# A change to a kernel

A Trainium2 kernel in raw Bass. Each change is traced through the code before it is run; then its result is given, and at the end why.

## The kernel

This version passes the check below. Parts that the changes do not touch are left out, as marked.

~~~python
from contextlib import ExitStack, contextmanager
import concourse.bass as bass
from concourse import mybir
F32 = mybir.dt.float32
F16 = mybir.dt.float16
I32 = mybir.dt.int32
U32 = mybir.dt.uint32
ALU = mybir.AluOpType
ACT = mybir.ActivationFunctionType
AX = mybir.AxisListType
P = 128
B = 4
T = 512
D = 256
C = D // P
TB = 128
NBLK = T // TB
NT = B * TB
E = 8
R = 8
# ... lines 21 to 23 left out
NEW = NE1 + 2
HW = 2 * H1
RU = 1024
RS = 4
UPS = 4
GATES = 4 * D
GC = GATES // P
S = 64.0
# ... lines 32 to 43 left out
RES_UNITS = [(a, min(RU, 1536 - a), S / 2) for a in range(0, 1536, RU)] + \
            [(a, min(RU, RES_COLS - a), S) for a in range(1536, RES_COLS, RU)]
NFACT = 6
F_UNITS = NFACT * C * 2
SETUP_UNITS = F_UNITS + len(RES_UNITS)
# ... lines 49 to 51 left out
TMPW = [("w1_0", C * D), ("w1_3", C * D), ("base0", C * D), ("base_down", C * D), ("base_upT", C * D), ("WhhT", C * D),
# ... lines 53 to 61 left out
TO, NTMP = offsets(TMPW)
# ... lines 63 to 80 left out
DB, AB = 4, 2
assert all(n % DB == 0 for n in SIZE["d"]) and all(n % AB == 0 for n in SIZE["a"])
# ... lines 83 to 112 left out
class Slots:
    def __init__(self, eng, step, block, always=None):
        self.eng, self.step, self.block, self.always = eng, step, block, always
        self.dyn, self.s = 0, 0
    def __call__(self):
        if self.step is not None:
            self.step(self.block, self.dyn, self.s)
        if self.always is not None:
            self.always()
        self.s += 1
    @contextmanager
    def repeat(self, lo, hi, width):
        start = self.s
        with self.eng.Fori(lo, hi) as r:
            self.dyn, self.s = r * width, start - lo * width
            yield r
        self.dyn, self.s = 0, start + (hi - lo) * width
    def bare(self, n):
        if self.step is not None:
            if n > 1:
                with self.repeat(0, n // 2, 2):
                    self()
                    self()
# ... lines 136 to 143 stand in the diff
    with ExitStack() as ctx:
        def sb(name, shape, dt=F32):
            return ctx.enter_context(nc.sbuf_tensor(name, shape, dt))
        def sem(name):
            return ctx.enter_context(nc.semaphore(name))
        WH, WL = sb("WH", [P, RES_COLS], F16), sb("WL", [P, RES_COLS], F16)
        EW = [[sb(f"EW{h}{i}", [P, 2 * HW], F16) for i in range(2)] for h in range(2)]
        GH = [sb(f"GH{i}", [P, M1 * NT], F16) for i in range(2)]
        GL = [sb(f"GL{i}", [P, M1 * NT], F16) for i in range(2)]
        RAW = [t[:, :].bitcast(F32)[:, h * RU:(h + 1) * RU] for t in (GH[0], GL[0]) for h in range(2)]
# ... lines 154 to 160 stand in the diff
        GAIN = sb("GAIN", [P, NEW * UPS])
        PG = sb("PG", [P, UPS])
        DWH = sb("DWH", [P, 3 * C * B * D], F16)
        DWL = sb("DWL", [P, 3 * C * B * D], F16)
        XP = sb("XP", [P, TB * GC * 2 * B], F16)
# ... lines 166 to 170 left out
        RES = sb("RES", [P, B * D])
# ... lines 172 to 174 left out
        TT = [sb(f"TT{i}", [P, NT]) for i in range(2)]
# ... lines 176 to 198 left out
        GE = sb("GE", [P, NE1 * B])
        GCUR = [sb(f"GCUR{i}", [P, B]) for i in range(2)]
        SM = sb("SM", [P, 64])
        ST = sb("ST", [P, 64])
        PW = sb("PW", [P, 8])
# ... lines 204 to 210 stand in the diff
        TG = sb("TG", [P, (GC + C) * B])
        WK = sb("WK", [P, 2 * C * B])
        DC = sb("DC", [P, C * B])
        TC = sb("TC", [P, C * B])
        HF = [sb(f"HF{i}", [P, C * B]) for i in range(2)]
        H16 = [sb(f"H16{i}", [P, C * 2 * B], F16) for i in range(2)]
        DP = [ctx.enter_context(nc.psum_tensor(f"DP{i}", [P, 512], F32)) for i in range(DB)]
        AP_ = [ctx.enter_context(nc.psum_tensor(f"AP{i}", [P, 512], F32)) for i in range(AB)]
        GP = [ctx.enter_context(nc.psum_tensor(f"GP{i}", [P, 512], F32)) for i in range(2)]
        s_const = sem("s_const")
        s_tmpw = sem("s_tmpw")
        s_idx = sem("s_idx")
        s_gen = sem("s_gen")
        raw_in = [sem(f"raw_in{i}") for i in range(RS)]
        raw_free = sem("raw_free")
# ... lines 226 to 228 left out
        split_out = [sem(f"split_out{i}") for i in range(RS)]
# ... lines 230 to 232 left out
        f_fill, f_evac, f_out, f_in, f_bias = (sem(n) for n in ("f_fill", "f_evac", "f_out", "f_in", "f_bias"))
        dw_fill, dw_sum, dw_hi, dw_lo = sem("dw_fill"), sem("dw_sum"), sem("dw_hi"), sem("dw_lo")
# ... lines 235 to 254 left out
        V, A_, PE, G = nc.vector, nc.scalar, nc.tensor, nc.gpsimd
# ... lines 256 to 260 left out
        def tmp(name, n, i=0):
            return TMP[:, TO[name] + i:TO[name] + i + n]
# ... lines 263 to 267 left out
        def ew(half, par, at, n):
            t = EW[half][par]
            return t[:, at:at + n], t[:, HW + at:HW + at + n]
        def dwp(which, b, c, at, n):
            o = ((which * B + b) * C + c) * D + at
            return DWH[:, o:o + n], DWL[:, o:o + n]
        def dbank(stage, i):
            return DP[place(stage, i)[1] % DB]
# ... lines 276 to 278 left out
            return t[:, start:start + n] if isinstance(start, int) else t[:, bass.ds(start, n)]
        def xp_pair(half):
            v = XP[:, :].rearrange("p (s q b) -> p b s q", q=2 * GC, b=B)
            return v[:, :, half * (TB // 2):(half + 1) * (TB // 2), :]
# ... lines 283 to 288 stand in the diff
            for dst, src in ((COL[:, :], a["cols"]), (ROW[:, :], a["rows"]), (RB[:, :], a["rb"]), (B1[:, :], a["b1"]),
                             (GAIN[:, :], a["gain"]), (CENT[:, :], a["tmpw"][:, TO["cent"]:TO["cent"] + C * E])):
                sp.dma_start(dst, src).then_inc(s_const, 16)
            sp.dma_start(LNX[:, :], a["cond"]).then_inc(s_const, 16)
# ... lines 293 to 309 stand in the diff
            for u in range(UPS):
                load(n + u, (n + u) % RS, a["stream"][0, :, u * RU:(u + 1) * RU], RU)
            with sp.Fori(1, NEW) as q:
                for u in range(UPS):
                    load(q * UPS + (n + u), (n + u) % RS,
                         a["stream"][bass.ds(q, 1), :, u * RU:(u + 1) * RU].squeeze(0), RU)
                    store(u, split[bass.ds(q - 1, 1), u // 2].squeeze(0))
            for u in range(UPS):
                sp.wait_ge(raw_free, n + NEW * UPS + u + 1)
                store(u, split[NEW - 1, u // 2])
            for u in range(UPS):
                sp.wait_ge(split_out[u], 16 * NEW)
            def half_set(e, half, par):
                src = split[e, half] if isinstance(e, int) else split[bass.ds(e, 1), half].squeeze(0)
                sp.dma_start(EW[half][par][:, :], src).then_inc(w_in[half][par], 16)
# ... lines 325 to 327 left out
            def sets(k, last):
                with sp.Fori(0, NE1 // 2) as p:
                    for j in range(2):
                        e = 2 * p + j
                        sp.wait_ge(a_fill, base("a", k, "C") + e * M1 + M1)
                        half_set(e + 2, 0, j)
                        sp.wait_ge(d_fill, base("d", k, "C") + e * B + (PLACE["d", "down"][1] + B))
                        half_set(e + 2, 1, j)
                if not last:
                    for par, stage, i in ((0, "exp2", 15), (1, "hid3", 23)):
                        sp.wait_ge(d_fill, d_count(k, stage, i))
                        half_set(par, 0, par)
                        half_set(par, 1, par)
            with sp.Fori(1, NBLK - 1) as k:
# ... lines 342 to 344 left out
            for half in range(2):
                for par in range(2):
                    sp.wait_ge(w_in[half][par], 16 * NBLK * (NEW // 2))
            sp.wait_ge(st_out, 16 * NBLK * B)
        @block.gpsimd
        def _(g):
            g.sem_inc(l_copy, 2)
            g.dma_start(RX[:, :].rearrange("p (b c) -> p b c", b=B),
                        a["x"][:, 0:TB, :].rearrange("b p c -> p b c")).then_inc(x_in, 16)
# ... lines 354 to 361 left out
            G.affine_select(out=IDH[:, :], in_=IDH[:, :], compare_op=ALU.not_equal, fill=1.0, base=0,
                            pattern=[[-1, P]], channel_multiplier=1).then_inc(s_gen, 1)
            g.wait_ge(s_ln, 1)
            G.tensor_tensor(SM[0:B, 2:3], SM[0:B, 1:2], PW[0:B, 0:1], ALU.pow).then_inc(s_lnp, 1)
# ... lines 366 to 379 stand in the diff
                if isinstance(dyn, int) and not isinstance(k, int):
                    g.sem_inc(s_mark, 1)
                h = HT[:, :].rearrange("p (q s) -> p q s", s=TB)
                h = h[:, :, s:s + 1] if isinstance(dyn, int) else h[:, :, bass.ds(dyn + s, 1)]
                G.tensor_copy(h, HF[s % 2][:, :].rearrange("p (q o) -> p q o", o=1)).then_inc(l_copy, 1)
            def load_x(k):
                g.wait_ge(r_row, base("rrow", k, "X"))
                g.sem_inc(s_mark, 1)
                src = a["x"][:, TB:2 * TB, :] if isinstance(k, int) else a["x"][:, bass.ds(k * TB + TB, TB), :]
                g.dma_start(RX[:, :].rearrange("p (b c) -> p b c", b=B), src.rearrange("b p c -> p b c")).then_inc(x_in, 16)
            def c_part(k, slot):
# ... lines 391 to 401 left out
                for j in range(B):
# ... lines 403 to 405 left out
                    dst = out[j, (k - 1) * TB:k * TB, :] if isinstance(k, int) else out[j, bass.ds((k - 1) * TB, TB), :]
                    g.dma_start(dst, RES[:, j * D:(j + 1) * D]).then_inc(st_out, 16)
            load_x(0)
            Slots(g, step, 0).bare(TB)
            with g.Fori(1, NBLK - 1) as k:
                load_x(k)
                slot = Slots(g, step, k)
                c_part(k, slot)
                slot.bare(TB - C_SLOTS)
            slot = Slots(g, step, NBLK - 1)
            c_part(NBLK - 1, slot)
            slot.bare(TB - C_SLOTS)
            c_part(NBLK, Slots(g, None, NBLK))
        @block.scalar
        def _(act):
            act.wait_ge(s_const, 16 * 9)
            act.wait_ge(s_lnT, 1)
            for c in range(C):
                A_.activation(HC[:, c * B:(c + 1) * B], DP[0][:, c * B:(c + 1) * B], ACT.Identity,
                              scale=col("g0", 1, c), bias=col("be0", 1, c)).then_inc(s_ae, 1)
                A_.activation(HC[:, (C + c) * B:(C + c + 1) * B], DP[0][:, c * B:(c + 1) * B], ACT.Identity,
                              scale=col("g3", 1, c), bias=col("be3", 1, c)).then_inc(s_ae, 1)
            act.wait_ge(s_hc, 1)
            for w in range(2):
                for m in range(C):
# ... lines 431 to 450 stand in the diff
                n = steps(k, dyn, s)
                act.wait_ge(l_pre, n)
                A_.activation(TG[:, 0:GC * B], PRE[:, :], ACT.Tanh, scale=1.0 / 128).then_inc(l_tg, 1)
                act.wait_ge(l_d, n)
                A_.activation(TC[:, :], DC[:, :], ACT.Tanh, scale=0.5).then_inc(l_tc, 1)
            def d_hi(k, stage, i, dst, scale=1.0):
                act.wait_ge(d_fill, d_count(k, stage, i))
                A_.activation(dst, dbank(stage, i)[:, :], ACT.Copy, scale=scale).then_inc(dh, 1)
            def a_split(fills, lows, frees, par, evac, hi_dst, view=None):
                act.wait_ge(a_fill, fills)
                act.wait_ge(al, lows)
                evac(TT[par])
                act.wait_ge(a_free, frees)
                A_.activation(hi_dst, TT[par][:, :] if view is None else view(TT[par]), ACT.Copy).then_inc(ah, 1)
            def split_a(k, stage, i, evac, hi_dst, view=None):
                a_split(a_count(k, stage, i), a_count(k, stage, i), a_count(k, stage, i, AB), i % 2, evac, hi_dst, view)
            def xp_half(k, half, ms):
                for m in ms:
                    def evac(t, m=m):
                        A_.activation(t[:, 0:NT // 2], abank(f"xp{half}", m)[:, 0:NT // 2], ACT.Identity,
                                      scale=2.0 if m >= 6 else 1.0, bias=LB0[:, m:m + 1]).then_inc(a_free, 1)
                    split_a(k, f"xp{half}", m, evac, xp_pair(half)[:, :, :, 2 * m],
                            lambda t: t[:, 0:NT // 2].rearrange("p (b s) -> p b s", b=B))
            def up(k, e, par, m):
                def evac(t):
                    A_.activation(t[:, :], abank("up", m)[:, :], ACT.Gelu, scale=IS,
# ... lines 477 to 480 left out
                a_split(n + 1, n + 1, n + 1 + AB, m % 2, evac, GH[par][:, m * NT:(m + 1) * NT])
            def a_part(k, slot):
                slot()
                for c in range(C):
                    d_hi(k, "xT", c, QH[:, c * NT:(c + 1) * NT])
                for m in range(C):
                    slot()
                    d_hi(k, "y0T", m, ZH[:, m * NT:(m + 1) * NT], IS)
                act.wait_ge(g_diff, plus(k, "diff", "A", 1))
                A_.activation(SM[:, 36:40], SM[:, 32:36], ACT.Tanh, scale=0.5).then_inc(g_tanh, 1)
                slot()
                slot()
                for j in range(B):
                    if j % 2 == 0:
                        slot()
                    d_hi(k, "h0T", j, KH[:, j * 512:(j + 1) * 512])
                slot()
                slot()
                for c in range(C):
                    d_hi(k, "x1T", c, QH[:, c * NT:(c + 1) * NT])
                for m in range(0, GC, 4):
                    slot()
                    xp_half(k, 0, range(m, m + 4))
            def c_part(k, slot, x):
                act.wait_ge(g_diff, plus(k, "diff", "C", 1))
                A_.activation(SC[:, 0:B * E], L[:, 0:B * E], ACT.Tanh, scale=0.5).then_inc(g_tanh, 1)
                for j in range(B):
                    act.wait_ge(d_fill, d_count(k, "uT", j))
                    A_.activation(JUNK[:, j * D:(j + 1) * D], dbank("uT", j)[:, 0:D], ACT.Square, scale=0.5,
# ... lines 510 to 533 left out
                for m in range(C):
# ... lines 535 to 538 left out
                    def evac(t, m=m):
                        for b in range(B):
                            ins = A_.activation(t[:, b * TB:(b + 1) * TB], abank("z2", m)[:, b * TB:(b + 1) * TB],
                                                ACT.Tanh, scale=IS, bias=HBT[:, m * B + b:m * B + b + 1])
# ... lines 543 to 545 left out
                A_.activation(SM[:, 36:40], SM[:, 32:36], ACT.Tanh, scale=0.5).then_inc(g_tanh, 1)
                slot.bare(10)
                for m in range(C):
                    slot()
                    if m == 0:
                        for c in range(C):
                            act.wait_ge(d_fill, d_count(k, "x3T", c))
                            A_.activation(YF[:, c * NT:(c + 1) * NT], dbank("x3T", c)[:, :], ACT.Copy).then_inc(x3f, 1)
                            d_hi(k, "x3T", c, QH[:, c * NT:(c + 1) * NT])
                    def evac(t, m=m):
                        A_.activation(t[:, :], abank("mid", m)[:, :], ACT.Gelu, scale=IS).then_inc(a_free, 1)
                    split_a(k, "mid", m, evac, ZH[:, m * NT:(m + 1) * NT])
                slot()
                for m in range(C):
                    act.wait_ge(yf, (k - 1) * C + m + 1)
                    A_.activation(QH[:, m * NT:(m + 1) * NT], YF[:, m * NT:(m + 1) * NT], ACT.Copy).then_inc(yh, 1)
                slot()
                act.wait_ge(g_diff, plus(k, "diff", "C", 3))
                A_.activation(SC[:, :], L[:, :], ACT.Tanh, scale=0.5).then_inc(g_tanh, 1)
                act.wait_ge(g_diff, plus(k, "diff", "C", 4))
                A_.activation(SM[:, 36:40], SM[:, 32:36], ACT.Tanh, scale=0.5).then_inc(g_tanh, 1)
                slot.bare(3)
                for j in range(B):
# ... lines 569 to 573 left out
                    A_.activation(TT[0][:, (j % 2) * 256:(j % 2) * 256 + 256].rearrange("p (v h) -> p v h", v=2),
                                  hv[:, :, 0, :], ACT.Tanh, scale=0.5).then_inc(hs_tanh, 1)
                slot()
                for v in range(2):
                    def evac(t, v=v):
                        A_.activation(t[:, :], abank("nT", v)[:, :], ACT.Identity,
# ... lines 580 to 592 stand in the diff
                    r = (SETUP_UNITS + u) % RS
                    for half in range(2):
                        slot()
                        if half == 0:
                            act.wait_ge(raw_in[r], q * 16 + 16 * ((SETUP_UNITS + u) // RS + 1))
                            if not isinstance(q, int):
                                act.wait_ge(split_out[u], q * 16)
                        o = half * (RU // 2)
                        A_.activation(STAGE[u][:, o:o + RU // 2], RAW[r][:, o:o + RU // 2], ACT.Identity,
                                      scale=PG[:, u:u + 1]).then_inc(e_hi, 1)
            split_set(0)
# ... lines 604 to 609 stand in the diff
            with act.Fori(1, NBLK - 1) as k:
                slot = Slots(act, step, k)
                c_part(k, slot, True)
                a_part(k, slot)
            slot = Slots(act, step, NBLK - 1)
            c_part(NBLK - 1, slot, True)
            slot.bare(TB - C_SLOTS)
            c_part(NBLK, none, False)
        @block.vector
        def _(dve):
            def done(sem_, n=1):
                V.drain().then_inc(sem_, n)
            done(raw_free, RS)
# ... lines 623 to 630 left out
            V.tensor_scalar(SM[0:B, 1:2], SM[0:B, 1:2], LN_EPS, None, ALU.add).then_inc(s_ln, 1)
            V.tensor_scalar(LB0[:, 0:6], col("lstm_b", 6), S, None, ALU.mult)
            V.tensor_scalar(LB0[:, 6:8], col("lstm_b", 2, 6), 2 * S, None, ALU.mult)
            V.tensor_scalar(GAIN[:, :], GAIN[:, :], S, None, ALU.mult)
# ... lines 635 to 641 left out
            V.tensor_tensor(h0v[:, :, 1, :], hfv[1], h0v[:, :, 0, :], ALU.subtract)
# ... lines 643 to 645 left out
            V.tensor_scalar(LNX[:, :], LNX[:, :], SM[0:B, 0:1], SM[0:B, 2:3], ALU.subtract, ALU.mult)
# ... lines 647 to 654 left out
            V.tensor_tensor(IDXF[:, :], IDXF[:, :], IDXG[:, :], ALU.add)
# ... lines 656 to 658 left out
                V.tensor_scalar(EQT[:, i * T:(i + 1) * T], IOTA[:, :], IDXF[:, 4 + i:5 + i], None, ALU.is_equal)
            done(s_eq)
            dve.wait_ge(s_in, 1)
            V.tensor_scalar(INSET[:, :], DP[3][:, 0:NBLK * B], 1.0, None, ALU.min)
            dve.wait_ge(s_hbt, 1)
# ... lines 664 to 697 stand in the diff
            done(res_lo)
            def step(k, dyn, s):
                j, n = s % 2, steps(k, dyn, s)
                h16 = H16[(j + 1) % 2][:, :].rearrange("p (c v b) -> p c v b", c=C, v=2)
                dve.wait_ge(l_pe, n)
                V.tensor_reduce(PRE[:, :].rearrange("p (c b) -> p c b", c=GC),
                                GP[j][:, 0:GC * 2 * B].rearrange("p (c v b) -> p c b v", v=2, b=B),
                                AX.X, ALU.add).then_inc(l_pre, 1)
                dve.wait_ge(l_tg, n)
                V.scalar_tensor_tensor(WK[:, :], TG[:, 0:16], 1.0, TG[:, 24:40], ALU.add, ALU.mult).then_inc(l_w, 1)
                dve.wait_ge(l_w, n)
                V.tensor_tensor(DC[:, :], WK[:, 0:8], WK[:, 8:16], ALU.add).then_inc(l_d, 1)
# ... lines 710 to 714 left out
                V.scalar_tensor_tensor(h16[:, :, 0, :], tov, 1.0, tcv, ALU.add, ALU.mult).then_inc(l_hi, 1)
                dve.wait_ge(l_copy, n)
                V.scalar_tensor_tensor(hfv[j], tov, 1.0, tcv, ALU.add, ALU.mult).then_inc(l_h, 1)
                dve.wait_ge(l_hi, steps(k, dyn, s, 2))
                dve.wait_ge(l_h, n)
                V.tensor_tensor(h16[:, :, 1, :], hfv[j], h16[:, :, 0, :], ALU.subtract).then_inc(l_lo, 1)
            def d_lo(k, stage, i, hi, dst, scale=1.0):
                dve.wait_ge(dh, h_count(k, stage, i))
                V.scalar_tensor_tensor(dst, dbank(stage, i)[:, :], scale, hi, ALU.mult, ALU.subtract).then_inc(d_free, 1)
# ... lines 724 to 726 left out
            def z_lo(k, stage, i):
                dve.wait_ge(ah, a_count(k, stage, i))
                V.tensor_tensor(ZL[:, i * NT:(i + 1) * NT], TT[i % 2][:, :], ZH[:, i * NT:(i + 1) * NT],
                                ALU.subtract).then_inc(al, 1)
            def up_lo(k, e, par, m):
                dve.wait_ge(ah, base("a", k, "C") + e * M1 + (m + 1))
                V.tensor_tensor(GL[par][:, m * NT:(m + 1) * NT], TT[m % 2][:, :], GH[par][:, m * NT:(m + 1) * NT],
                                ALU.subtract).then_inc(al, 1)
            def down_add(k, e, par, j):
                dve.wait_ge(d_fill, base("d", k, "C") + e * B + (PLACE["d", "down"][1] + j + 1))
                r = RES[:, j * D:(j + 1) * D]
                V.scalar_tensor_tensor(r, dbank("down", j)[:, 0:D], GCUR[par][:, j:j + 1], r,
                                       ALU.mult, ALU.add).then_inc(d_free, 1)
            def xp_half(k, half, ms):
                for m in ms:
                    xv = xp_pair(half)
                    dve.wait_ge(ah, a_count(k, f"xp{half}", m))
                    V.tensor_tensor(xv[:, :, :, 2 * m + 1], TT[m % 2][:, 0:NT // 2].rearrange("p (b s) -> p b s", b=B),
                                    xv[:, :, :, 2 * m], ALU.subtract).then_inc(al, 1)
            def filled(k, stage, i):
                dve.wait_ge(d_fill, d_count(k, stage, i))
            def top2(src, n=E):
# ... lines 749 to 756 left out
                V.tensor_tensor(SM[:, 32:36], mxv[:, :, 0], mxv[:, :, 1], ALU.subtract)
            def softmax2(tanhs, scale):
                dve.wait_ge(g_tanh, tanhs)
                V.tensor_scalar(SM[:, 40:44], SM[:, 36:40], 0.5 * scale, 0.5 * scale, ALU.mult, ALU.add)
                V.tensor_scalar(SM[:, 44:48], SM[:, 36:40], -0.5 * scale, 0.5 * scale, ALU.mult, ALU.add)
# ... lines 762 to 770 left out
            def a_part(k, slot):
# ... lines 772 to 785 left out
                V.tensor_scalar(GTT[0:E, 0:NT], dbank("g0T", 0)[0:E, :], S, None, ALU.mult).then_inc(d_free, 1)
# ... lines 787 to 789 left out
                for j in range(B):
# ... lines 791 to 796 left out
                    V.scalar_tensor_tensor(hb[:, :], dbank("h0", j)[:, :], IS, row("bd", 512), ALU.mult, ALU.add).then_inc(d_free, 1)
# ... lines 798 to 806 left out
                for j in range(B):
# ... lines 808 to 810 left out
                    V.scalar_tensor_tensor(RW[:, j * D:(j + 1) * D], dbank("out0", j)[:, 0:D], IS,
                                           RX[:, j * D:(j + 1) * D], ALU.mult, ALU.add).then_inc(d_free, 1)
# ... lines 813 to 822 left out
            def c_part(k, slot, x):
# ... lines 824 to 877 left out
                for j in range(B):
                    filled(k, "bias1", j)
                    r = RES[:, j * D:(j + 1) * D]
                    V.tensor_tensor(r, dbank("bias1", j)[:, 0:D], r, ALU.add).then_inc(d_free, 1)
# ... lines 882 to 937 left out
                for j in range(B):
                    filled(k, "bias2", j)
                    r = RES[:, j * D:(j + 1) * D]
                    V.tensor_tensor(r, dbank("bias2", j)[:, 0:D], r, ALU.add).then_inc(d_free, 1)
# ... lines 942 to 964 left out
                for m in range(C):
                    filled(k, "y3T", m)
                    y = YF[:, m * NT:(m + 1) * NT]
                    V.scalar_tensor_tensor(y, dbank("y3T", m)[:, :], IS, y, ALU.mult, ALU.add).then_inc(d_free, 1)
                    done(yf)
                    dve.wait_ge(yh, (k - 1) * C + m + 1)
                    V.tensor_tensor(QL[:, m * NT:(m + 1) * NT], y, QH[:, m * NT:(m + 1) * NT], ALU.subtract).then_inc(yl, 1)
# ... lines 972 to 1025 left out
                def gated(j):
# ... lines 1027 to 1038 left out
                    for v in range(2):
                        V.tensor_scalar(SM[:, 16 + 2 * j + v:17 + 2 * j + v], ST[:, 17 + 2 * v:18 + 2 * v], LN_EPS, None, ALU.add)
                    done(p_in)
                def normed(j):
                    _, _, qv = views(j)
                    dve.wait_ge(p_out, plus(k, "pow", "C", 2 + j))
                    for v in range(2):
                        V.tensor_scalar(NTM[:, (v * B + j) * P:(v * B + j + 1) * P], qv[:, v, :], ST[:, 16 + 2 * v:17 + 2 * v],
                                        SM[:, 24 + 2 * j + v:25 + 2 * j + v], ALU.subtract, ALU.mult)
                for j in range(B):
# ... lines 1049 to 1054 left out
                    for w in range(4):
# ... lines 1056 to 1062 left out
                        for h in range(2):
# ... lines 1064 to 1066 left out
                            ins = V.scalar_tensor_tensor(hb[:, 0:256], dbank("hid3", 6 * j + 1 + w)[:, h * 256:(h + 1) * 256],
                                                         GA[:, j * E + e:j * E + e + 1], hb[:, 0:256], ALU.mult, ALU.add)
                        ins.then_inc(d_free, 1)
                    filled(k, "hid3", 6 * j + 5)
                    V.scalar_tensor_tensor(hb[:, 256:512], dbank("hid3", 6 * j + 5)[:, 0:256], IS, hb[:, 256:512],
                                           ALU.mult, ALU.add).then_inc(d_free, 1)
# ... lines 1073 to 1078 left out
                for j in range(B):
# ... lines 1080 to 1083 left out
                    r = RES[:, j * D:(j + 1) * D]
                    filled(k, "out3", 6 * j)
                    V.tensor_tensor(r, dbank("out3", 6 * j)[:, 0:D], r, ALU.add).then_inc(d_free, 1)
                    for w in range(4):
                        V.drain()
                        filled(k, "out3", 6 * j + 1 + w)
                        for h in range(2):
# ... lines 1091 to 1093 left out
                            ins = V.scalar_tensor_tensor(r, dbank("out3", 6 * j + 1 + w)[:, h * D:(h + 1) * D],
                                                         GE[:, j * 9 + e:j * 9 + e + 1], r, ALU.mult, ALU.add)
# ... lines 1096 to 1098 left out
                    V.scalar_tensor_tensor(r, dbank("out3", 6 * j + 5)[:, 0:D], GE[:, j * 9 + E:j * 9 + E + 1], r,
                                           ALU.mult, ALU.add).then_inc(d_free, 1)
                    done(r_row)
            none = Slots(dve, None, 0, V.drain)
            a_part(-1, none)
            slot = Slots(dve, step, 0, V.drain)
            for m in range(0, GC, 4):
# ... lines 1106 to 1111 stand in the diff
                done(pg_ready)
                for u in range(UPS):
                    r = (SETUP_UNITS + u) % RS
                    for half in range(2):
                        slot()
                        dve.wait_ge(e_hi, q * (2 * UPS) + (2 * u + half + 1))
                        o = half * (RU // 2)
                        ins = V.scalar_tensor_tensor(STAGE[u][:, RU + o:RU + o + RU // 2], RAW[r][:, o:o + RU // 2],
                                                     PG[:, u:u + 1], STAGE[u][:, o:o + RU // 2], ALU.mult, ALU.subtract)
                        if half:
                            ins.then_inc(raw_free, 1)
            split_set(0)
            with slot.repeat(1, NEW, 2 * UPS) as q:
                split_set(q)
            slot.bare(BARE0)
            a_part(0, slot)
            with dve.Fori(1, NBLK - 1) as k:
                slot = Slots(dve, step, k, V.drain)
                c_part(k, slot, True)
                a_part(k, slot)
            slot = Slots(dve, step, NBLK - 1, V.drain)
            c_part(NBLK - 1, slot, True)
            slot.bare(TB - C_SLOTS)
            rows_in(NBLK - 1)
            V.drain()
            c_part(NBLK, none, False)
        @block.tensor
        def _(pe):
            def products(dst, terms, start=True, stop=True):
                n = len(terms) * 3
                i = 0
                for (ah_, al_), (bh_, bl_) in terms:
                    for l_, r_ in ((al_, bh_), (ah_, bl_), (ah_, bh_)):
                        ins = PE.matmul(dst, l_, r_, start=start and i == 0, stop=stop and i == n - 1)
                        i += 1
                return ins
            pe.sem_inc(a_free, AB)
            pe.wait_ge(s_gen, 6)
            pe.wait_ge(s_ln, 2)
# ... lines 1151 to 1157 stand in the diff
                    for c in range(C):
                        ins = PE.matmul(DP[1][:, (w * C + m) * B:(w * C + m + 1) * B],
                                        tmp("w1_3" if w else "w1_0", P, c * D + m * P),
                                        HC[:, (w * C + c) * B:(w * C + c + 1) * B], start=c == 0, stop=c == C - 1)
            ins.then_inc(s_hc, 1)
            pe.wait_ge(s_eq, 1)
            for k in range(NBLK):
                for i in range(4):
                    ins = PE.matmul(DP[3][:, k * B:(k + 1) * B], EQT[:, i * T + k * TB:i * T + (k + 1) * TB],
                                    EQB[:, i * B:(i + 1) * B], start=i == 0, stop=i == 3)
            ins.then_inc(s_in, 1)
            for m in range(C):
                for c in range(C):
                    ins = PE.matmul(DP[2][:, m * B:(m + 1) * B], tmp("WhhT", P, c * D + m * P), col("condT", B, c * B),
# ... lines 1172 to 1202 stand in the diff
                PE.matmul(g[:, 0:64], IDH[:, :], at(XP, s * 64 if isinstance(dyn, int) else dyn * 64 + s * 64, 64),
                          start=True, stop=False)
                def wh(hi, c, m):
                    w = WH if hi else WL
                    o = OFF["Wh_ifo"] + c * 768 + m * P if m < 6 else OFF["Wh_g"] + c * 256 + (m - 6) * P
                    return w[:, o:o + P]
                pe.wait_ge(l_hi, n)
                for m in range(GC):
                    for c in range(C):
                        PE.matmul(g[:, m * 8:m * 8 + 4], wh(False, c, m), h[:, c * 8:c * 8 + 4], start=False, stop=False)
                pe.wait_ge(l_lo, n)
                for m in range(GC):
                    for c in range(C):
                        ins = PE.matmul(g[:, m * 8:m * 8 + 8], wh(True, c, m), h[:, c * 8:c * 8 + 8], start=False,
# ... lines 1217 to 1226 left out
            def transposes(k, stage, src):
                for c in range(C):
                    d_wait(k, stage, c)
                    for j in range(B):
                        ins = PE.transpose(dbank(stage, c)[:, j * P:(j + 1) * P],
                                           src[:, j * D + c * P:j * D + (c + 1) * P], IDF[:, :])
                    ins.then_inc(d_fill, 1)
            def gate_transposes(k, stage, i, src, n, js):
                d_wait(k, stage, i)
                for j in js:
                    ins = PE.transpose(dbank(stage, i)[0:n, (j - js[0]) * P:(j - js[0] + 1) * P], src[:, j * n:(j + 1) * n],
                                       IDF[:, :])
                ins.then_inc(d_fill, 1)
            def xp_half(k, half, ms):
                qv = [t[:, :].rearrange("p (c b s) -> p c b s", c=C, b=B) for t in (QH, QL)]
                hs = slice(half * (TB // 2), (half + 1) * (TB // 2))
# ... lines 1243 to 1247 left out
            def a_part(k, slot):
# ... lines 1249 to 1252 left out
                for m in range(C):
                    slot()
                    d_wait(k, "y0T", m)
                    for b in range(B):
                        ins = products(dbank("y0T", m)[:, b * TB:(b + 1) * TB],
                                       [(dwp(0, b, c, m * P, P), pair(QH, QL, c * NT + b * TB, TB)) for c in range(C)])
# ... lines 1259 to 1307 left out
            def up_chunk(k, p, par, m):
                if m == 0:
                    pe.wait_ge(w_in[0][par], p * 16 + ((k - 1) * (16 * (NEW // 2)) + 16))
# ... lines 1311 to 1313 left out
            def down(k, p, par, j, h):
                if j == 0 and h == 0:
                    pe.wait_ge(w_in[1][par], p * 16 + ((k - 1) * (16 * (NEW // 2)) + 16))
# ... lines 1317 to 1325 left out
            def set_in(k, par):
                for half in range(2):
                    pe.wait_ge(w_in[half][par], k * (16 * (NEW // 2)))
            def c_part(k, slot, x):
                pe.wait_ge(l_copy, k * TB + 2)
# ... lines 1331 to 1414 left out
                for m in range(C):
                    slot()
                    if m == 0:
                        pe.wait_ge(r_row, plus(k, "rrow", "C", 2 * B))
                        transposes(k, "x3T", RES)
                        all_freed(k, "x3T", C - 1)
                    a_wait(k, "mid", m)
                    for b in range(B):
                        ins = products(abank("mid", m)[:, b * TB:(b + 1) * TB],
                                       [(dwp(1, b, c, m * P, P), pair(QH, QL, c * NT + b * TB, TB)) for c in range(C)])
# ... lines 1425 to 1427 left out
                for m in range(C):
                    d_wait(k, "y3T", m)
                    for b in range(B):
                        ins = products(dbank("y3T", m)[:, b * TB:(b + 1) * TB],
                                       [(dwp(2, b, c, m * P, P), pair(ZH, ZL, c * NT + b * TB, TB)) for c in range(C)])
# ... lines 1433 to 1444 left out
                for j in range(B):
# ... lines 1446 to 1450 left out
                    PE.matmul(dbank("hid3", 6 * j)[:, :], GTT[0:9, j * P:(j + 1) * P], RB[0:9, RBO["eb12"]:RBO["eb12"] + 512],
# ... lines 1452 to 1465 left out
                for v in range(2):
                    a_wait(k, "nT", v)
                    for j in range(B):
                        ins = PE.transpose(abank("nT", v)[:, j * P:(j + 1) * P], NTM[:, (v * B + j) * P:(v * B + j + 1) * P],
                                           IDF[:, :])
                    ins.then_inc(a_fill, 1)
                for j in range(B):
                    slot()
                    d_wait(k, "out3", 6 * j)
                    PE.matmul(dbank("out3", 6 * j)[:, 0:D], GTT[0:9, NT + j * P:NT + (j + 1) * P],
# ... lines 1476 to 1478 left out
                    for w in range(4):
                        d_wait(k, "out3", 6 * j + 1 + w)
                        products(dbank("out3", 6 * j + 1 + w)[:, :],
                                 [(pair(ZH, ZL, j * P, P), res("ew3", w * 512, 512))]).then_inc(d_fill, 1)
# ... lines 1483 to 1490 stand in the diff
                slot()
# ... lines 1492 to 1497 stand in the diff
            a_part(0, slot)
            with pe.Fori(1, NBLK - 1) as k:
                slot = Slots(pe, step, k)
                c_part(k, slot, True)
                a_part(k, slot)
            slot = Slots(pe, step, NBLK - 1)
            c_part(NBLK - 1, slot, True)
            slot.bare(TB - C_SLOTS)
            c_part(NBLK, none, False)
def host_layout(i):
# ... lines 1508 to 1514 left out
    def factor(w, b):
        w = w.reshape(C, P, C, P, 2, R // 2).transpose(2, 4, 1, 0, 5, 3)
        return w.reshape(C * 2, P, RU), b.reshape(D, R).T
    n = D * R
    w0, b0 = g["L0_cond_w2"], g["L0_cond_b2"]
    w3, b3 = g["L3_cond_W2"], g["L3_cond_bias2"]
    facts = [factor(w0[:, s * n:(s + 1) * n], b0[s * n:(s + 1) * n]) for s in (0, 1)]
    facts += [factor(w3[:, s * n:(s + 1) * n], b3[s * n:(s + 1) * n]) for s in (2, 3, 1, 0)]
# ... lines 1523 to 1525 left out
    resident = {
# ... lines 1527 to 1540 left out
    ones = np.ones((P, UPS), np.float32)
    gain = [np.concatenate([column(gains[e]), ones[:, C:]], 1) for e in range(NE1)] + [ones] * (NEW - NE1)
# ... lines 1543 to 1549 left out
    tmpw = {"w1_0": chunked(g["L0_cond_w1"]), "w1_3": chunked(g["L3_cond_W1"]), "base0": chunked(g["L0_cond_base_layer"]),
            "base_down": chunked(g["L3_cond_base_down"]), "base_upT": chunked(g["L3_cond_base_up"].T),
# ... lines 1552 to 1577 left out
def build(nc, arrays):
# ... lines 1579 to 1582 left out
    turn = nc.dram_tensor("turned_factors", (NFACT, B, 2 * C * 512), F32, kind="Internal").ap()
# ... lines 1584 to 1592 left out
~~~

## The check

Each version is built for the chip and then run in the instruction-level simulator with its race detector on. The run must end, and the outputs must be finite and agree with the reference within bounds. A version can fail by a data race, a semaphore race, a deadlock, NaN or inf, wrong values, a read of memory that it has not written, or a refusal by the build. The simulator fills memory that was never written with NaN and refuses most reads of bytes that still belong to an earlier tile.

## Change 1, to the kernel above

~~~diff
--- before.py
+++ after.py
@@ -136,8 +136,10 @@
             if n % 2:
                 self()
 F_GROUP = 4 * C
-F_LAG = 4
-BARE0 = TB - 3 - NEW * 2 * UPS - 11
+F_SLOTS = (2, 2, 2, 2, 2, 1, 1, 1, 1, 1, 1)
+assert F_GROUP + sum(F_SLOTS) == F_UNITS
+DW0_AT = 4
+BARE0 = TB - 3 - 2 * B - NEW * 2 * UPS - 11
 C_SLOTS = 117
 assert C_SLOTS + 11 == TB
 def adaln_lstm_moe(nc, a, out, split, turn):
@@ -154,7 +156,6 @@
         STAGE = [t[:, h * 2 * RU:(h + 1) * 2 * RU] for t in (GH[1], GL[1]) for h in range(2)]
         KH, KL = GH[1][:, 0:4 * 4 * P], GH[1][:, 4 * 4 * P:8 * 4 * P]
         JUNK = GH[0][:, :].bitcast(F32)
-        FT = GH[1][0:R, :].bitcast(F32)
         EQT, EQB = GL[1][:, 0:4 * T], sb("EQB", [P, 4 * B], F16)
         B1 = sb("B1", [P, NE1 * M1])
         B1CUR = [sb(f"B1CUR{i}", [P, M1]) for i in range(2)]
@@ -204,7 +205,8 @@
         NTM = sb("NTM", [P, 2 * B * P])
         LNX = sb("LNX", [B, D])
         HID = sb("HID", [P, 2 * C * B])
-        FO = [EW[h][i][0:B, :].bitcast(F32) for h in range(2) for i in range(2)]
+        FO = [EW[h][i][0:B, :].bitcast(F32) for h, i in ((0, 0), (0, 1), (1, 0))]
+        FT = [t[0:R, :].bitcast(F32) for t in (GL[1], GL[1], EW[1][1])]
         FB = [t[0:R, 0:NFACT * D // 2] for t in (UT, YF)]
         HC = sb("HC", [P, 2 * C * B])
         PRE = sb("PRE", [P, GC * B])
@@ -283,6 +285,10 @@
         def steps(k, dyn, s, n=1):
             return k * TB + (s + n) if isinstance(dyn, int) else k * TB + dyn + (s + n) if not isinstance(k, int) \
                 else dyn + (k * TB + s + n)
+        def res_unit(i):
+            return F_GROUP + i
+        def f_unit(f):
+            return f if f < F_GROUP else f + len(RES_UNITS)
         RBO = {"bu": 0, "b2": 256, "eb": 512, "eb12": 768, "b3": 1280}
         @block.sync
         def _(sp):
@@ -293,17 +299,18 @@
             for i in range(2):
                 sp.dma_start(FB[i], a["factor_bias"][:, i * NFACT * D // 2:(i + 1) * NFACT * D // 2]).then_inc(s_const, 16)
             sp.dma_start(TMP[:, 0:NTMP], a["tmpw"]).then_inc(s_tmpw, 16)
+            sp.dma_start(RES[:, 0:2 * C * D], a["tmpw"][:, TO["base_down"]:TO["base_down"] + 2 * C * D]).then_inc(s_tmpw, 16)
             sp.dma_start(IDXI[:, :], a["idx"]).then_inc(s_idx, 16)
             def load(n, slot, src, width):
                 sp.wait_ge(raw_free, n + 1)
                 sp.dma_start(RAW[slot][:, 0:width], src).then_inc(raw_in[slot], 16)
-            n = 0
-            for f in range(F_UNITS):
-                load(n, n % RS, a["factors"][f], RU)
-                n += 1
-            for o, w, _ in RES_UNITS:
-                load(n, n % RS, a["resident"][:, o:o + w], w)
-                n += 1
+            for f in range(F_GROUP):
+                load(f, f % RS, a["factors"][f], RU)
+            for i, (o, w, _) in enumerate(RES_UNITS):
+                load(res_unit(i), res_unit(i) % RS, a["resident"][:, o:o + w], w)
+            for f in range(F_GROUP, F_UNITS):
+                load(f_unit(f), f_unit(f) % RS, a["factors"][f], RU)
+            n = SETUP_UNITS
             def store(u, dst):
                 sp.dma_start(dst.rearrange("p (v c) -> p v c", v=2)[:, :, (u % 2) * RU:(u % 2 + 1) * RU],
                              STAGE[u].rearrange("p (v c) -> p v c", v=2)).then_inc(split_out[u], 16)
@@ -366,14 +373,14 @@
             for w3 in range(F_UNITS // F_GROUP):
                 for f in (2 * w3, 2 * w3 + 1):
                     g.wait_ge(f_evac, 2 * C * (f + 1))
-                    g.dma_start(turn[f], FO[f % 4]).then_inc(f_out, 16)
+                    g.dma_start(turn[f], FO[f % 3]).then_inc(f_out, 16)
                 g.wait_ge(f_out, 16 * (2 * w3 + 2))
-                if w3:
-                    g.wait_ge(dw_fill, B * w3)
+                if w3 == 1:
+                    g.wait_ge(dw_fill, B)
                 src = turn[2 * w3:2 * w3 + 2].rearrange("w b (c h r d) -> w h r b c d", c=C, h=2, r=R // 2)
                 for w in range(2):
                     for h in range(2):
-                        dst = FT[h * (R // 2):(h + 1) * (R // 2), w * B * D:(w + 1) * B * D]
+                        dst = FT[w3][h * (R // 2):(h + 1) * (R // 2), w * B * D:(w + 1) * B * D]
                         g.dma_start(dst.rearrange("r (b c d) -> r b c d", b=B, c=C), src[w, h]).then_inc(f_in, 16)
             def step(k, dyn, s):
                 g.wait_ge(l_h, steps(k, dyn, s))
@@ -431,20 +438,22 @@
                     A_.activation(HID[:, (w * C + m) * B:(w * C + m + 1) * B],
                                   DP[1][:, (w * C + m) * B:(w * C + m + 1) * B], ACT.Gelu,
                                   bias=col("b1_3" if w else "b1_0", 1, m)).then_inc(s_h, 1)
-            for n in range(F_UNITS + F_LAG):
-                if n < F_UNITS:
-                    act.wait_ge(f_fill, n + 1)
-                    f, u = divmod(n, 2 * C)
-                    if f >= 4 and u == 0:
-                        act.wait_ge(f_out, 16 * (f - 3))
-                    A_.activation(FO[f % 4][:, u * 512:(u + 1) * 512], GP[n % 2][0:B, :], ACT.Copy).then_inc(f_evac, 1)
-                g, r = divmod(n + 1 - F_LAG, F_GROUP)
-                if g > 0 and r == 0:
-                    for t in range((g - 1) * B, g * B):
-                        act.wait_ge(dw_sum, t + 1)
-                        A_.activation(DWH[:, t * 2 * D:(t + 1) * 2 * D], TT[t % 2][:, :], ACT.Copy, scale=S).then_inc(dw_hi, 1)
+            def factor(n):
+                act.wait_ge(f_fill, n + 1)
+                f, u = divmod(n, 2 * C)
+                if f >= 3 and u == 0:
+                    act.wait_ge(f_out, 16 * (f - 2))
+                A_.activation(FO[f % 3][:, u * 512:(u + 1) * 512], GP[n % 2][0:B, :], ACT.Copy).then_inc(f_evac, 1)
+            def matrix_hi(t):
+                act.wait_ge(dw_sum, t + 1)
+                A_.activation(DWH[:, t * 2 * D:(t + 1) * 2 * D], TT[t % 2][:, :], ACT.Copy, scale=S).then_inc(dw_hi, 1)
+            for n in range(F_GROUP):
+                factor(n)
             for i, (o, w, sc) in enumerate(RES_UNITS):
-                n = F_UNITS + i
+                if i == DW0_AT:
+                    for t in range(B):
+                        matrix_hi(t)
+                n = res_unit(i)
                 act.wait_ge(raw_in[n % RS], 16 * (n // RS + 1))
                 A_.activation(WH[:, o:o + w], RAW[n % RS][:, 0:w], ACT.Copy, scale=sc).then_inc(w_hi, 1)
             def step(k, dyn, s):
@@ -580,13 +589,21 @@
                                       scale=col("s_g" if v else "sel_g"), bias=col("s_b" if v else "sel_b")).then_inc(a_free, 1)
                     split_a(k, "nT", v, evac, ZH[:, v * NT:(v + 1) * NT])
                 slot.bare(B)
+            def factors(k, dyn, s):
+                first = F_GROUP + sum(F_SLOTS[:s])
+                for n in range(first, first + F_SLOTS[s]):
+                    factor(n)
+            act.wait_ge(dw_lo, B)
+            a_part(-1, Slots(act, factors, -1))
             none = Slots(act, None, 0)
-            a_part(-1, none)
             slot = Slots(act, step, 0)
             for m in range(0, GC, 4):
                 slot()
                 xp_half(0, 1, range(m, m + 4))
             slot.bare(1)
+            for t in range(B, 3 * B):
+                slot()
+                matrix_hi(t)
             def split_set(q):
                 act.wait_ge(pg_ready, q + 1)
                 for u in range(UPS):
@@ -604,6 +621,7 @@
             with slot.repeat(1, NEW, 2 * UPS) as q:
                 split_set(q)
             slot.bare(BARE0)
+            act.wait_ge(dw_lo, 3 * B)
             for u in range(UPS):
                 act.wait_ge(split_out[u], 16 * NEW)
             a_part(0, slot)
@@ -664,34 +682,39 @@
             for m in range(C):
                 V.tensor_scalar(HBT[:, m * B:(m + 1) * B], DP[2][:, m * B:(m + 1) * B], col("bhh", 1, m),
                                 col("bih", 1, m), ALU.add, ALU.add)
-            dve.wait_ge(s_tmpw, 16)
+            dve.wait_ge(s_tmpw, 32)
             for c in range(C):
                 o = TO["base0"] + c * D + c * P
                 V.tensor_tensor(TMP[:, o:o + P], TMP[:, o:o + P], IDF[:, :], ALU.add)
             V.drain()
-            ftv = FT[:, :].rearrange("r (w b d) -> r w b d", w=2, b=B)
-            for w3 in range(F_UNITS // F_GROUP):
+            def factor_bias(w3):
                 dve.wait_ge(f_in, 16 * 4 * (w3 + 1))
+                ftv = FT[w3].rearrange("r (w b d) -> r w b d", w=2, b=B)
                 for w in range(2):
                     f, o = divmod(2 * w3 + w, NFACT // 2)
                     V.tensor_tensor(ftv[:, w, :, :], ftv[:, w, :, :],
                                     FB[f][:, o * D:(o + 1) * D].unsqueeze(1).to_broadcast([R, B, D]), ALU.add)
                 done(f_bias)
-                base_ = ("base0", "base_down", "base_upT")[w3]
-                for b in range(B + 1):
-                    t = w3 * B + b
-                    if b < B:
-                        dve.wait_ge(dw_fill, t + 1)
-                        V.drain()
-                        V.tensor_tensor(TT[t % 2][:, :], DP[2 + t % 2][:, :], tmp(base_, C * D), ALU.add).then_inc(dw_sum, 1)
-                    if b:
-                        t -= 1
-                        dve.wait_ge(dw_hi, t + 1)
-                        V.scalar_tensor_tensor(DWL[:, t * 2 * D:(t + 1) * 2 * D], TT[t % 2][:, :], S,
-                                               DWH[:, t * 2 * D:(t + 1) * 2 * D], ALU.mult, ALU.subtract).then_inc(dw_lo, 1)
-                V.drain()
+            def matrix_sum(t):
+                w3 = t // B
+                dve.wait_ge(dw_fill, t + 1)
+                V.drain()
+                V.tensor_tensor(TT[t % 2][:, :], DP[2 + t % 2][:, :],
+                                RES[:, (w3 - 1) * C * D:w3 * C * D] if w3 else tmp("base0", C * D), ALU.add).then_inc(dw_sum, 1)
+            def matrix_lo(t):
+                dve.wait_ge(dw_hi, t + 1)
+                V.scalar_tensor_tensor(DWL[:, t * 2 * D:(t + 1) * 2 * D], TT[t % 2][:, :], S,
+                                       DWH[:, t * 2 * D:(t + 1) * 2 * D], ALU.mult, ALU.subtract).then_inc(dw_lo, 1)
+            dve.wait_ge(raw_free, RS + F_GROUP)
             for i, (o, w, sc) in enumerate(RES_UNITS):
-                n = F_UNITS + i
+                if i == DW0_AT:
+                    factor_bias(0)
+                    for t in range(B):
+                        matrix_sum(t)
+                        if t:
+                            matrix_lo(t - 1)
+                    matrix_lo(B - 1)
+                n = res_unit(i)
                 dve.wait_ge(w_hi, i + 1)
                 V.scalar_tensor_tensor(WL[:, o:o + w], RAW[n % RS][:, 0:w], sc, WH[:, o:o + w],
                                        ALU.mult, ALU.subtract).then_inc(raw_free, 1)
@@ -1106,6 +1129,15 @@
                 slot()
                 xp_half(0, 1, range(m, m + 4))
             slot.bare(1)
+            for w3 in range(1, 3):
+                factor_bias(w3)
+            dve.wait_ge(raw_free, RS + SETUP_UNITS)
+            for t in range(B, 3 * B):
+                slot()
+                matrix_sum(t)
+                if t > B:
+                    matrix_lo(t - 1)
+            matrix_lo(3 * B - 1)
             def split_set(q):
                 V.drain()
                 V.tensor_copy(PG[:, :], at(GAIN, q * UPS, UPS))
@@ -1151,7 +1183,7 @@
             for c in range(C):
                 ins = PE.transpose(DP[0][:, c * B:(c + 1) * B], LNX[:, c * P:(c + 1) * P], IDF[0:B, 0:B])
             ins.then_inc(s_lnT, 1)
-            pe.wait_ge(s_tmpw, 16)
+            pe.wait_ge(s_tmpw, 32)
             pe.wait_ge(s_ae, 2 * C)
             for w in range(2):
                 for m in range(C):
@@ -1172,31 +1204,31 @@
                                     start=c == 0, stop=c == C - 1)
             ins.then_inc(s_hbt, 1)
             pe.wait_ge(s_h, 2 * C)
-            ftv = FT[:, :].rearrange("r (w b d) -> r w b d", w=2, b=B)
-            for n in range(F_UNITS + F_LAG):
-                if n < F_UNITS:
-                    which = n // (2 * C)
-                    pe.wait_ge(raw_in[n % RS], 16 * (n // RS + 1))
-                    if n >= 2:
-                        pe.wait_ge(f_evac, n - 1)
-                    for kc in range(C):
-                        o = ((0 if which < 2 else C) + kc) * B
-                        ins = PE.matmul(GP[n % 2][0:B, :], HID[:, o:o + B], RAW[n % RS][:, kc * 512:(kc + 1) * 512],
-                                        start=kc == 0, stop=kc == C - 1)
-                    ins.then_inc(f_fill, 1)
-                    PE.drain().then_inc(raw_free, 1)
-                g, r = divmod(n + 1 - F_LAG, F_GROUP)
-                if g > 0 and r == 0:
-                    pe.wait_ge(f_bias, g)
-                    for b in range(B):
-                        t = (g - 1) * B + b
-                        if t >= 2:
-                            pe.wait_ge(dw_sum, t - 1)
-                        for cc in range(C):
-                            ins = PE.matmul(DP[2 + t % 2][:, cc * D:(cc + 1) * D], ftv[:, 0, b, cc * P:(cc + 1) * P],
-                                            ftv[:, 1, b, :], start=True, stop=True)
-                        ins.then_inc(dw_fill, 1)
-            pe.wait_ge(dw_lo, 12)
+            def factor(n):
+                o, r = (0 if n < F_GROUP else C) * B, f_unit(n)
+                pe.wait_ge(raw_in[r % RS], 16 * (r // RS + 1))
+                if n >= 2:
+                    pe.wait_ge(f_evac, n - 1)
+                for kc in range(C):
+                    ins = PE.matmul(GP[n % 2][0:B, :], HID[:, o + kc * B:o + (kc + 1) * B],
+                                    RAW[r % RS][:, kc * 512:(kc + 1) * 512], start=kc == 0, stop=kc == C - 1)
+                ins.then_inc(f_fill, 1)
+                PE.drain().then_inc(raw_free, 1)
+            def matrix(t):
+                if t % B == 0:
+                    pe.wait_ge(f_bias, t // B + 1)
+                ftv = FT[t // B].rearrange("r (w b d) -> r w b d", w=2, b=B)
+                if t >= 2:
+                    pe.wait_ge(dw_sum, t - 1)
+                for cc in range(C):
+                    ins = PE.matmul(DP[2 + t % 2][:, cc * D:(cc + 1) * D], ftv[:, 0, t % B, cc * P:(cc + 1) * P],
+                                    ftv[:, 1, t % B, :], start=True, stop=True)
+                ins.then_inc(dw_fill, 1)
+            for n in range(F_GROUP):
+                factor(n)
+            for t in range(B):
+                matrix(t)
+            pe.wait_ge(dw_lo, B)
             pe.wait_ge(res_lo, 1)
             def step(k, dyn, s):
                 n, g, h = steps(k, dyn, s), GP[s % 2], H16[s % 2]
@@ -1483,8 +1515,13 @@
                     d_wait(k, "out3", 6 * j + 5)
                     products(dbank("out3", 6 * j + 5)[:, 0:D],
                              [(pair(ZH, ZL, NT + j * P, P), res("sw3", 0, D))]).then_inc(d_fill, 1)
+            def factors(k, dyn, s):
+                first = F_GROUP + sum(F_SLOTS[:s])
+                for n in range(first, first + F_SLOTS[s]):
+                    factor(n)
+            a_part(-1, Slots(pe, factors, -1))
             none = Slots(pe, None, 0)
-            a_part(-1, none)
+            pe.wait_ge(f_evac, F_UNITS)
             pe.wait_ge(al, base("a", 0, "X") + 2)
             slot = Slots(pe, step, 0)
             for m in range(0, GC, 4):
@@ -1492,6 +1529,10 @@
                 xp_half(0, 1, range(m, m + 4))
             slot.bare(1)
             pe.wait_ge(al, base("a", 0, "A") + 2)
+            for t in range(B, 3 * B):
+                slot()
+                matrix(t)
+            pe.wait_ge(dw_lo, 3 * B)
             pe.sem_inc(s_mark, 1)
             slot.bare(NEW * 2 * UPS)
             slot.bare(BARE0)
~~~

### Trace

1. Hunks in order.
 - Constants: `F_SLOTS` has 11 entries, `DW0_AT = 4`, and `BARE0` shrinks by 2*B = 8.
 - Buffers: FT moves from GH[1] to GL[1], GL[1], EW[1][1]; FO has three buffers instead of four.
 - Helpers `res_unit` and `f_unit` renumber the RAW units.
 - SP: a second DMA on s_tmpw into RES; load order is factors 0-7, resident units, factors 8-23.
 - GpSimd: FO[f % 3], `FT[w3]`, and the dw_fill wait only for w3 == 1.
 - ACT: factors 8-23 run in the slots of `a_part(-1)`, matrices 0-3 inside the resident loop, matrices 4-11 in eight step slots. There are new dw_lo waits.
 - DVE: `factor_bias`, `matrix_sum` and `matrix_lo` are split the same way, with raw_free waits.
 - PE: `factor` and `matrix` are split, with s_tmpw 32, f_evac and dw_lo waits.

2. Counts. F_UNITS = 6*2*2 = 24 and F_GROUP = 8. F_SLOTS sums to 5*2 + 6 = 16, so the assert holds. ACT's `a_part` has 1 + 2 + 2 + 2 + 2 + 2 = 11 slots, one per entry. PE's and DVE's slot lines are partly left out. The step total loses 8 from BARE0 and gains 8 from `for t in range(B, 3 * B): slot()` on ACT, DVE and PE alike; GpSimd keeps `bare(TB)`. Consistent.

3. raw_free has two incrementers, PE and DVE. Can they mix? PE gives 8 for factors 0-7. DVE waits `raw_free, RS + F_GROUP` = 12 before its first resident increment. PE reaches factor 8 only after `pe.wait_ge(res_lo, 1)`, which follows the last resident unit. Before split increments DVE waits RS + SETUP_UNITS. The increments come in unit order, and load n waits n + 1. raw_in is one semaphore per slot, with `r // RS + 1`. Sound.

4. RES as the copy of base_down and base_upT. TMPW puts base_down and base_upT next to each other, 512 columns each, and RES has B*D = 1024. `RES[:, (w3 - 1) * C * D:w3 * C * D]` picks 0:512 for w3 = 1 and 512:1024 for w3 = 2. Both DMAs share s_tmpw, but DVE and PE wait for 32, the full total. The printed RES accumulations are in c_part, after matrix 11.

5. FT sizes and aliases. STAGE cuts GL[1] into two pieces of 2*RU, so 4096 fp16 columns, 2048 fp32; FT needs 2*B*D = 2048. EQT shares GL[1]: its PE reads precede factor 0 on PE, whose f_fill leads to f_evac and only then to the DMAs into FT[0]. FT[1] over FT[0]: `g.wait_ge(dw_fill, B)` comes after matrix 3's matmuls. STAGE over FT[1]: ACT passes matrix_hi(11) first. Each closes.

6. Banks. Factors 8-23 use GP[n % 2] while no step runs, and `pe.wait_ge(f_evac, F_UNITS)` guards the first step. Matrix 4 writes DP[2] after f_bias 2, which DVE gives only after its own a_part and xp work; a_part(0) follows `pe.wait_ge(dw_lo, 3 * B)`. TT[0] is rewritten by sum 6 after lo 4, which waited for hi 4 on ACT. No collision here.

7. Does the factor chain deadlock? PE factor n waits f_evac n - 1, meaning ACT's factor n - 2. PE slot 1 (10, 11) needs ACT 8, 9 from slot 0; PE slot 5 (18) needs ACT 16 from slot 4. ACT n = 12 (f = 3) needs f_out 16, n = 20 (f = 5) needs f_out 48. GpSimd needs f_evac 12 and 16 for those DMAs, and dw_fill 4, already met. No cycle in the printed lines.

8. FO reuse: which DMA does each f_out wait name? f = 3 waits 16 and f = 4 waits 32. ACT waited `dw_lo, B` before a_part(-1), and that lies behind f_bias 1, f_in 64 and `g.wait_ge(f_out, 32)`, so both are already settled. f = 5 waits 48, to reuse FO[2] after DMA 2 has read it. GpSimd issues DMA 2 at f_evac 12 and DMA 3 at f_evac 16, with no wait between, on one f_out. ACT reaches n = 20 after f_evac 20, so DMA 3 may be in flight. The Trainium skill's DMA page says each of 16 engines posts its own +1, and that two DMAs in flight on one semaphore can satisfy a threshold before the earlier one lands. So 48 can be 32 plus parts of 2 and 3. In the old code the first reuse was f = 4, with counts 16 and 32 settled by the dw_sum wait after n = 11. This threshold is new, and nothing orders it.

9. f_in, the same question. `factor_bias(w3)` waits 16*4*(w3 + 1): 64, 128, 192. Group 0's four DMAs are alone, because groups 1 and 2 need f_evac beyond 8, and ACT passes that only after dw_lo 4. For group 1 GpSimd issues four DMAs into FT[1]. Then w3 = 2 waits only f_evac 20 and 24, then `f_out, 96`, and issues four more on f_in. The dw_fill wait that used to hold group 2 behind group 1's consumption is now only `if w3 == 1`. No line waits for f_in 128 before group 2's DMAs.

10. When does DVE wait 128? After all of a_part(-1), xp_half(0, 1) and `slot.bare(1)`; factors 8-23 are spread through a_part(-1), so group 2 may well be issued by then. `f_out` 96 orders the turn writes. All are GpSimd DMAs, but the same page says two DMAs through one engine or queue are not ordered in completion.

11. Does the rest of the kernel rely on such ordering? raw_in, split_out and w_in are one semaphore per slot, and f_out for the pairs is waited at its full total. The wait of step 8 is an exception introduced by this change.

12. Weighing. Arithmetic, banks, aliases and liveness hold in the printed lines. One wait can be met by increments of different DMAs: `f_out` 48 on ACT. Values would likely come out right in an ordinary schedule, so the expected failure is the detector's report of a semaphore race. The remaining doubt is whether it treats DMAs of one queue as ordered.

Verdict before the run: it fails with a semaphore race (chance of passing: 27 in 100).

### Result

The version failed with a semaphore race.

~~~text
SemaphoreRace: Activation (I-997) waits for semaphore $124 f_out >= 48, which can be met by Pool (I-457) (incremented it to 48) and also by Pool (I-457) (incremented it to 48), Pool (I-459) (incremented it to 64), Pool (I-467) (incremented it to 80): on hardware the wait may pass after either.
~~~

## Trying a fix

Step 8 found this: ACT's `f_out >= 48` means I-457, DMA 2 into `turn[2]`; I-459 (64) and I-467 (80) are DMAs 3 and 4, issued unordered. GpSimd must wait per DMA. For steps 9 and 10's `f_in` 128 a wait is added too.

~~~diff
--- before.py
+++ after.py
@@ -375,5 +375,7 @@
                     g.wait_ge(f_evac, 2 * C * (f + 1))
                     g.dma_start(turn[f], FO[f % 3]).then_inc(f_out, 16)
-                g.wait_ge(f_out, 16 * (2 * w3 + 2))
+                    g.wait_ge(f_out, 16 * (f + 1))
+                if w3:
+                    g.wait_ge(f_in, 16 * 4 * w3)
                 if w3 == 1:
                     g.wait_ge(dw_fill, B)
~~~

Each `turn` DMA now follows the full count of the one before it, so 48 can only mean DMAs 0 to 2. Group 2's `f_in` increments follow 128, so DVE's wait is settled too. The added waits need only DMAs already issued, hence no new cycle and no new counts. The remaining risk is a fault hidden by the first one, likely in left-out `a_part` lines that may share `RES`, `RAW` or the `FB` memory. Chance of passing: 77 in 100.

The patched version passed the check.

The run confirms that the version passes with both waits (not run on a chip), but not which wait was needed. The patch cures the printed fault. "DMAs 3 and 4, issued unordered" is false for DMA 4, which follows `f_out` 64. It gives up the overlap within each pair, though only DMA 3 needed holding; one `f_out` per `FO` buffer would keep it. `RES`, `RAW` and `FB` rested on left-out lines.

## Why change 1 failed

The deciding rule, from the Trainium skill's DMA page, is that a threshold names the DMAs that it counts only if no further DMA on that semaphore can post before they have landed. Before the change, `f_out` 16 and 32 were settled by the `dw_sum` wait at n = 11, and `dw_fill` 8 kept group 2 behind DVE's `f_in` 128. By that page a chip is exposed too: `FO[2]` could be overwritten while DMA 2 still reads it (not run).

The trace in hindsight. Step 8 decided it, and it holds: threshold 48, with DMAs 2 and 3 in flight together.

The message settles step 12's doubt for this wait: the detector does not take the increments of Pool's DMAs 2 and 3 on `f_out` as ordered. The `f_in` 128 wait of steps 9 and 10 was never reported. The patched version also has `g.wait_ge(f_in, 128)` before group 2, but no run tested it alone. The `f_in` 64 wait before group 1 adds nothing that `dw_fill` 4 did not already order.

Step 2's DVE and PE slot counts, and step 7's absence of a cycle, rest partly on left-out lines of `a_part`, as those steps say. Step 5 gives no size for `FT[2]`, whose `EW` width depends on `H1`, not printed.

To carry over. When a buffer ring shrinks or a wait that drained a group of DMAs is removed, recompute each reuse threshold and ask whether a later DMA on the same semaphore can be issued before the named one has landed.
